# A change to a kernel

A Trainium2 kernel in raw Bass. Each change is traced through the code before it is run; then its result is given, and at the end why.

## The inputs

From the reference program:

~~~python
kernel_name = 'mk_flamingo_gated_d4_seqx_r8_7a48c4'
~~~

The reference program's inputs, by name, type and shape:

~~~text
x: float32 [8, 128, 128]
ctx_1024: float32 [8, 77, 128]
mask_Bx1xS2_ik0: int32 [8, 1, 77]
mask_Bx1xSxS2_ik1: int32 [8, 1, 128, 77]
g_xattn: float32 [4]
g_ffn: float32 [4]
L0_xattn_Wu: float32 [128, 32]
L0_xattn_Wv: float32 [128, 32]
L0_ffn_gate_w: float32 [8, 128]
L0_ffn_wg: float32 [8, 128, 176]
L0_ffn_wu: float32 [8, 128, 176]
L0_ffn_wd: float32 [8, 176, 128]
L0_ffn_swg: float32 [128, 352]
L0_ffn_swu: float32 [128, 352]
L0_ffn_swd: float32 [352, 128]
L1_xattn_Wq: float32 [128, 128]
L1_xattn_bq: float32 [128]
L1_ffn_ln_g: float32 [128]
L1_ffn_ln_b: float32 [128]
L1_ffn_router_w: float32 [128, 8]
L1_ffn_up_W: float32 [8, 128, 512]
L1_ffn_up_b: float32 [8, 512]
L1_ffn_down_W: float32 [8, 512, 128]
L1_ffn_down_b: float32 [8, 128]
L1_ffn_spec0_W: float32 [2, 512, 512]
L1_ffn_spec0_b: float32 [2, 512]
L1_ffn_ln0_g: float32 [2, 512]
L1_ffn_ln0_b: float32 [2, 512]
L1_ffn_spec1a_W: float32 [2, 512, 256]
L1_ffn_spec1a_b: float32 [2, 256]
L1_ffn_spec1b_W: float32 [2, 256, 512]
L1_ffn_spec1b_b: float32 [2, 512]
L1_ffn_ln1_g: float32 [2, 512]
L1_ffn_ln1_b: float32 [2, 512]
L1_ffn_spec2_W: float32 [2, 512, 512]
L1_ffn_spec2_b: float32 [2, 512]
L2_xattn_W: float32 [128, 256]
L2_xattn_b: float32 [128]
L2_ffn_w_gate: float32 [352, 128]
L2_ffn_w_up: float32 [352, 128]
L2_ffn_w_down: float32 [128, 352]
L3_xattn_Wq: float32 [8, 8]
L3_xattn_Wk: float32 [8, 8]
L3_xattn_Wv: float32 [8, 8]
L3_xattn_Wo: float32 [128, 128]
L3_xattn_bo: float32 [128]
L3_ffn_router_w: float32 [128, 8]
L3_ffn_router_b: float32 [8]
L3_ffn_w1: float32 [8, 128, 512]
L3_ffn_b1: float32 [8, 512]
L3_ffn_w2: float32 [8, 512, 128]
L3_ffn_b2: float32 [8, 128]
~~~

## The kernel

This version passes the check below. Parts that the changes do not touch are left out, as marked.

~~~python
import numpy as np
import concourse.bass as bass
from concourse import mybir
from contextlib import ExitStack
B, S, D = 8, 128, 128
T = B * S
KC = 77
NH, DK = 16, 8
R0 = 32
E = 8
HALF = 512
TH = HALF // S
I0 = 176
# ... lines 14 to 16 left out
QB = 16
EPS = 1e-5
MASKED = -1.0e30
RAWCOLS, WCOLS = 3072, 6144
# ... lines 21 to 26 stand in the diff
    for n in range(max(len(x) + i for i, x in enumerate(lists))):
        for i, x in enumerate(lists):
            if 0 <= n - i < len(x):
                out.append(x[n - i])
    return out
def plan():
    areas = []
    at = dict(raw=0)
    def area(unit, kind, base, cols, rows=128):
        raw = at["raw"] if at["raw"] + cols <= RAWCOLS else 0
        at["raw"] = raw + cols
        areas.append(dict(unit=unit, kind=kind, base=base, cols=cols, rows=rows, raw=raw, n=len(areas)))
# ... lines 39 to 59 left out
        return dict(kind=kind, layer=layer, e=e, h=h, i=i, unit=unit, **more)
    def strips(unit, kinds=None):
        out = []
        for a in areas:
            if a["unit"] == unit and (kinds is None or a["kind"] in kinds):
                n = -(-a["cols"] // HALF)
                for k in range(n):
                    c0, c1 = a["cols"] * k // n, a["cols"] * (k + 1) // n
                    out.append(dict(kind="split", layer=None, unit=unit, area=a, c0=c0, c1=c1, last=k == n - 1))
        return out
    def group(kind, layer, e, h, n, **more):
        return [piece(kind, layer, e, h, i, **more) for i in range(n)]
    route = lambda: [dict(kind="route", part=k) for k in range(5)]
# ... lines 73 to 89 stand in the diff
        g = group("down", layer, e, h, 4, buf=buf)
        turned = [piece("wgt", layer, e, k, 0) for k in range(2)]
        spread = lambda h: [piece("spread", layer, e, h, 0)]
# ... lines 93 to 97 left out
    def with_weighing(order):
        out, seen, due = [], set(), []
        for s in order:
# ... lines 101 to 106 left out
            elif due and s["kind"] in JOBS:
                s = due.pop(0)
                out.append(piece("weigh", s["layer"], s["e"], s["h"], 0))
        return out + [piece("weigh", s["layer"], s["e"], s["h"], 0) for s in due]
# ... lines 111 to 117 stand in the diff
        nxt = up(e + 1, 0) if e + 1 < E else []
        if e + 1 >= E:
            new = []
        elif e % 4 == 2:
            new = strips(E0P + e + 1)
        elif e % 4 == 3:
            new = strips(E0P + e + 1, ("up", "down"))
        else:
            new = strips(E0P + e + 1)
        if e % 4 == 2 and e + 2 < E:
            new = new + strips(E0P + e + 2, ("inner",))
        q = []
# ... lines 130 to 136 stand in the diff
            o += weave(spec("turn", 1, 4, buf=3, hi="act"), down(e, 0), nxt[:2])
            o += weave(nxt[2:], down(e, 1))
        elif e % 4 == 1:
# ... lines 140 to 153 left out
    for n in range(len(x) + 2):
# ... lines 155 to 158 left out
        more = strips(E0P + E + n // 2 + 2) if n % 2 == 0 and n // 2 + 2 < E else []
# ... lines 160 to 162 left out
    for layer in (1, 3):
        order[layer] = with_weighing(order[layer])
# ... lines 165 to 167 left out
    for layer in (0, 1, 3):
# ... lines 169 to 216 left out
def program(nc, a, out):
# ... lines 218 to 220 left out
    BEFORE, ORDER, READERS, SLOT_FREE, AREAS = plan()
    NRING = len(RING)
    LAST0, LAST1, LAST3 = ORDER[0][-1], ORDER[1][-1], ORDER[3][-1]
    def group(ring, g):
        return ring[:, (g % 3) * GH * KC:(g % 3 + 1) * GH * KC]
    def area_source(r):
        u, kind = r["unit"], r["kind"]
# ... lines 228 to 235 left out
        layer, e = (1, u - E0P) if u < E0P + E else (3, u - E0P - E)
# ... lines 237 to 255 left out
    with ctx:
# ... lines 257 to 260 left out
        X = sb("X", [128, B, D])
        XN = sb("XN", [128, B, D])
        XT = sb("XT", [128, T])
# ... lines 264 to 267 left out
        CT = sb("CT", [128, B * KC])
# ... lines 269 to 280 left out
        G = sb("G", [128, 4, HALF])
        turned_at = nc.sbuf_base
        SN = sb("SN", [128, 2, 4 * HALF])
        XM = nc.alloc_sbuf_tensor_at("XM", [128, B, D], fp32, offset=turned_at + 4 * 2 * NH * KC)
# ... lines 285 to 287 left out
        BDK = nc.alloc_sbuf_tensor_at("BDK", [128, 2, NH * KC], fp32, offset=turned_at)
        HID = [(H1h[:, 0, :], H1l[:, 0, :]), (H1h[:, 1, :], H1l[:, 1, :]),
               (H2h[:, 0, :], H2l[:, 0, :]), (H2h[:, 1, :], H2l[:, 1, :])]
# ... lines 291 to 305 stand in the diff
        QC = ATT[:, 1024:2048]
        QD = ATT[:, 2048:3072]
        XQ = ATT2[:, 0:T]
# ... lines 309 to 311 left out
        ident = sb("ident", [128, 128])
# ... lines 313 to 322 left out
        WQ1 = sb("WQ1", [128, D])
        BQ1 = sb("BQ1", [128, 1])
        LNG = sb("LNG", [128, 2])
# ... lines 326 to 364 left out
        QS = sb("QS", [128, 2, 64])
        PS = [ctx.enter_context(nc.psum_tensor(f"PS{i}", [128, HALF], fp32)) for i in range(8)]
        in_x, in_ctx, in_first, in_small = sem("in_x"), sem("in_ctx"), sem("in_first"), sem("in_small")
# ... lines 368 to 374 left out
        var_ready, rstd_ready, xn_ready = sem("var_ready"), sem("rstd_ready"), sem("xn_ready")
        xnt_full, xt_ready = sem("xnt_full"), sem("xt_ready")
        xth_ready, xtl_ready = sem("xth_ready"), sem("xtl_ready")
# ... lines 378 to 381 left out
        q_full, q_ready = sem("q_full"), sem("q_ready")
# ... lines 383 to 385 left out
        bdk_ready, s_full, sub_done, exp_done = sem("bdk_ready"), sem("s_full"), sem("sub_done"), sem("exp_done")
        pt_full, pt_act, pt_dve, o_full, o_done = sem("pt_full"), sem("pt_act"), sem("pt_dve"), sem("o_full"), sem("o_done")
# ... lines 388 to 393 left out
        y0_full, y0_copied, y_turned = sem("y0_full"), sem("y0_copied"), sem("y_turned")
# ... lines 395 to 397 left out
        split_done, down_full, down_free = sem("split_done"), sem("down_full"), sem("down_free")
# ... lines 399 to 405 left out
        def copied_out(g):
            return (pt_dve, g // NG + 1) if g % NG == NG - 1 else (pt_act, (NG - 1) * (g // NG) + g % NG + 1)
# ... lines 408 to 418 left out
        def weights(r, c0, c1, rows=None):
# ... lines 420 to 427 left out
        SMALL = [
# ... lines 429 to 449 left out
        SMALL_IN = 16 * len(SMALL)
# ... lines 451 to 484 left out
        def _(pool):
# ... lines 486 to 506 left out
            def rstd(*steps):
                for k in steps:
                    h = NORM_HALF[k]
                    c = slice(TH * h, TH * h + TH)
                    pool.wait_ge(var_ready, k + 1)
                    g.tensor_tensor(RSTD[:, c], VE[:, c], MHALF[:, c], ALU.pow).then_inc(rstd_ready, 1)
# ... lines 513 to 516 left out
                g.tensor_tensor(lo, RAW[0:r["rows"], r["raw"] + s["c0"]:r["raw"] + s["c1"]], hi.bitcast(fp32),
                                ALU.subtract).then_inc(lo_done, 1)
# ... lines 519 to 533 left out
            def prepare(layer):
                for s in BEFORE[layer]:
                    low_part(s)
            def head_keys(layer, kt, some):
                first = 0 if layer == 1 else B
                for b in some:
                    b += first
                    if b >= 2:
                        pool.wait_ge(s_full, NG * (b - 1))
                    keys = kt[:, (b - first) * KC:(b - first + 1) * KC].rearrange("p (o k) -> p o k", o=1)
                    heads = HM[:, :].rearrange("p (h o) -> p h o", o=1)
                    g.tensor_tensor(BDK[:, b % 2, :].rearrange("p (h k) -> p h k", h=NH),
                                    keys.to_broadcast([128, NH, KC]), heads.to_broadcast([128, NH, KC]),
                                    ALU.mult).then_inc(bdk_ready, 1)
# ... lines 548 to 555 left out
            step(g.memset(V1[:, :, :], 1.0))
            g.tensor_copy(V1[:, :, :].rearrange("k b (h d) -> k b h d", h=NH)[:, :, :, 0:DK],
                          CTX[:, :, :].rearrange("k b (h d) -> k b h d", h=NH)).then_inc(v1_ready, 1)
# ... lines 559 to 568 stand in the diff
            mixture(1)
            rstd(10, 11)
            prepare(3)
# ... lines 572 to 579 left out
        def _(act):
            s = nc.scalar
            for dst, src in FIRST:
# ... lines 583 to 609 stand in the diff
                    if kind == "wgt":
                        act.wait_ge(ring_full, j + 1)
                        copy(WGT[:, h * HALF:(h + 1) * HALF], bank[0:96, :]).then_inc(act_freed, 1)
                    elif kind == "spread":
# ... lines 614 to 617 left out
                        copy(WB[:, (d % 2) * HALF:(d % 2 + 1) * HALF], bank[:, :]).then_inc(act_freed, 1)
                    elif kind == "gate_up":
# ... lines 620 to 623 left out
                        s.activation(G[:, k % 4, 0:2 * I0], bank[:, 0:2 * I0], ACT.Silu).then_inc(act_freed, 1)
                    elif kind == "turn0":
                        act.wait_ge(ring_full, j + 1)
                        rows = 128 if i < 2 else 2 * I0 - 256
                        copy(HID[s_["buf"]][0][0:rows, i * HALF:(i + 1) * HALF], bank[0:rows, :]).then_inc(act_high, 1)
                    else:
# ... lines 630 to 633 left out
                        scale = 1.0
                        if layer == 3:
                            func, bias = ACT.Relu, FB3[:, 4 * e + i:4 * e + i + 1]
                        elif kind == "up":
                            func, bias = ACT.Gelu, UB1[:, 4 * e + i:4 * e + i + 1]
                        elif kind == "spec1a":
                            func, bias = ACT.Gelu, SB1[:, 2 * (e // 4) + i:2 * (e // 4) + i + 1]
                        elif kind == "spec2":
                            func, bias = ACT.Gelu, SB1[:, 4 + 4 * (e // 4) + i:5 + 4 * (e // 4) + i]
                        else:
                            at = 8 * (e % 4) + 4 * (e // 4) + i
                            func = ACT.Gelu if e % 4 == 0 else ACT.Identity
                            scale, bias = LG1[:, at:at + 1], LB1[:, at:at + 1]
                        last = s.activation(G[:, k % 4, :], bank[:, :], func, bias=bias, scale=scale)
                        if s_["hi"] == "act":
                            last = s.activation(HID[s_["buf"]][0][:, i * HALF:(i + 1) * HALF], bank[:, :], func,
                                                bias=bias, scale=scale)
                        last.then_inc(act_freed, 1)
            def attention(first, scale):
                g0 = first * NG
                for i in range(B * NG + EVAC_LAG):
# ... lines 655 to 661 stand in the diff
                        if i >= 3:
                            act.wait_ge(pt_full, g - 2)
# ... lines 664 to 669 stand in the diff
            for i in range(2):
                act.wait_ge(ctxt_full, i + 1)
                copy(CT[:, i * 4 * KC:(i + 1) * 4 * KC], PS[4 + i][:, 0:4 * KC]).then_inc(ct_ready, 1)
            act.wait_ge(in_first, 16 * len(FIRST))
            s.activation(TG[:, :], GB[:, :], ACT.Tanh).then_inc(tg_ready, 1)
            for i in range(2):
                act.wait_ge(a0_up, i + 1)
                copy(VP0[:, i * 4 * KC:(i + 1) * 4 * KC], PS[2 + i][0:R0, 0:4 * KC]).then_inc(a0_upc, 1)
            turned(0)
            for i in range(2):
                act.wait_ge(a0_up, i + 3)
                copy(U0T[:, i * HALF:(i + 1) * HALF], PS[i][0:R0, :]).then_inc(a0_upc, 1)
            for i in range(2):
                act.wait_ge(a0_sub, i + 1)
                c = slice(i * 4 * KC, (i + 1) * 4 * KC)
                s.activation(PB[:, c], SUB[:, c], ACT.Exp, scale=float(R0) ** -0.5).then_inc(a0_exp, 1)
            for i in range(2):
                act.wait_ge(a0_pt, i + 1)
                copy(PT[:, i * HALF:(i + 1) * HALF], PS[6 + i][0:KC, :]).then_inc(a0_ptc, 1)
            def gate(n):
                act.wait_ge(dif_ready, n + 1)
# ... lines 691 to 706 stand in the diff
                copy(K3T[:, i * 4 * KC:(i + 1) * 4 * KC], PS[2 + i][:, 0:4 * KC]).then_inc(k3_ready, 1)
            for i in range(2):
                act.wait_ge(v3_full, i + 1)
# ... lines 710 to 730 left out
            for p in range(B // 2):
                if p + 1 < B // 2:
                    silu(p + 1)
                for t in (2 * p, 2 * p + 1):
                    m = 3 * S * (t % 2)
                    act.wait_ge(f2_t, t + 1)
                    copy(HQT[:, m:m + 2 * S], PS[4 + t % 2][:, 0:2 * S])
                    copy(HQT[0:I2 - 256, m + 2 * S:m + 3 * S], PS[4 + t % 2][0:I2 - 256, 2 * S:3 * S]).then_inc(f2_tc, 1)
# ... lines 739 to 745 stand in the diff
            mixture(2, 3)
        @block.vector
        def _(dve):
# ... lines 749 to 755 left out
            def now(ins):
                step(ins)
                settle()
            def tg(i):
                return TG[:, i:i + 1]
            def moments(h, src):
                for t in range(TH * h, TH * h + TH):
                    step(v.bn_stats(ST[:, t, :], src[:, t, :]))
            def variances(n, h):
                settle()
                for t in range(TH * h, TH * h + TH):
                    step(v.bn_aggr(MV[:, t, :], ST[:, t, :]))
                settle()
                c = slice(TH * h, TH * h + TH)
                v.tensor_scalar(VE[:, c], MV[:, c, 1], EPS, None, ALU.add).then_inc(var_ready, 1)
            def stats(n, h, src):
                moments(h, src)
                variances(n, h)
            def scaled(n, h, src, dst):
                dve.wait_ge(rstd_ready, NORM_STEP[n, h] + 1)
                for t in range(TH * h, TH * h + TH):
                    v.tensor_scalar(dst[:, t, :], src[:, t, :], MV[:, t, 0:1], RSTD[:, t:t + 1],
                                    ALU.subtract, ALU.mult).then_inc(xn_ready, 1)
            def norm(n, src, dst, arrive=None):
                for h in range(2):
                    if arrive:
                        arrive(h)
                    stats(n, h, src)
                for h in range(2):
                    scaled(n, h, src, dst)
            def low_of_xt(n, halves=range(2)):
                for h in halves:
                    dve.wait_ge(xth_ready, 2 * n + h + 1)
                    c = slice(h * HALF, (h + 1) * HALF)
                    v.tensor_tensor(XTl[:, c], XT[:, c], XTh[:, c].bitcast(fp32), ALU.subtract).then_inc(xtl_ready, 1)
            def high_part(s):
                r = s["area"]
                if s["strip"] == r["first"]:
                    dve.wait_ge(loaded[r["n"]], 16 * len(area_loads(r)))
                    if r["after_unit"] is not None:
                        unit_used(dve, r["after_unit"])
                hi, _ = weights(r, s["c0"], s["c1"])
                v.tensor_copy(hi, RAW[0:r["rows"], r["raw"] + s["c0"]:r["raw"] + s["c1"]]).then_inc(hi_done, 1)
            def prepare(layer):
                for s in BEFORE[layer]:
                    high_part(s)
# ... lines 802 to 853 left out
            def mixture(n, layer):
# ... lines 855 to 887 left out
                for s in ORDER[layer]:
                    kind, i, j = s["kind"], s.get("i"), s["job"]
                    h, e = s.get("h"), s.get("e")
                    ready, late = late, []
# ... lines 892 to 899 left out
                    elif kind == "gate_up":
                        bank = ring_bank(layer, j + 1)
# ... lines 902 to 905 left out
                        if e == 0:
                            parts = [(0, 2 * I0, tg(4))]
                        else:
                            x = t * E + 2 * e - 2
# ... lines 910 to 916 stand in the diff
                        bank = ring_bank(layer, j)
                        rows = 128 if i < 2 else 2 * I0 - 256
                        hi, lo = (m[0:rows, i * HALF:(i + 1) * HALF] for m in HID[s["buf"]])
                        dve.wait_ge(act_high, s["hid"])
                        v.tensor_tensor(lo, bank[0:rows, :], hi.bitcast(fp32), ALU.subtract).then_inc(split_done, 1)
                    elif kind in ("up", "spec1a", "spec2", "turn"):
                        hi, lo = (m[:, i * HALF:(i + 1) * HALF] for m in HID[s["buf"]])
                        full = G[:, s["g"] % 4, :]
# ... lines 925 to 927 left out
                        v.tensor_tensor(lo, full, hi.bitcast(fp32), ALU.subtract).then_inc(split_done, 1)
                    elif kind in ("spec0", "spec1b"):
                        tile_stats(s)
                        late = [s]
                        if i == TH - 1:
                            for m in ready:
                                tile_scale(m)
# ... lines 935 to 944 stand in the diff
                    now(v.tensor_tensor(stream(h), PS[6 + h][:, :], stream(h), ALU.add))
                return arrive
            def gated(full, bank, gain):
                def arrive(h):
                    dve.wait_ge(full, h + 1)
                    now(v.scalar_tensor_tensor(stream(h), PS[bank + h][:, :], gain, stream(h), ALU.mult, ALU.add))
                return arrive
            def stream_plus_norm(h):
                xn = XN[:, TH * h:TH * h + TH, :].rearrange("p b d -> p (b d)")
                return v.scalar_tensor_tensor(stream(h), xn, tg(5), stream(h), ALU.mult, ALU.add)
            def first_half_normed(i):
# ... lines 956 to 961 left out
                elif i == 6:
                    dve.wait_ge(xn_ready, TH * (NORM_STEP[3, 0] + 1))
# ... lines 964 to 970 left out
            def attention(first, layer):
                g0 = first * NG
                def bank(g):
                    return PS[g % 3][:, 0:GH * KC].rearrange("p (h k) -> p h k", h=GH)
                def peak(g):
                    dve.wait_ge(s_full, g + 1)
                    v.tensor_reduce(MX[:, (g % 4) * GH:(g % 4 + 1) * GH], bank(g), AX.X, ALU.max).then_inc(max_done, 1)
                def below(g):
# ... lines 979 to 981 left out
                    top = MX[:, (g % 4) * GH:(g % 4 + 1) * GH].rearrange("p (h o) -> p h o", o=1)
                    v.tensor_tensor(group(SUB, g).rearrange("p (h k) -> p h k", h=GH), bank(g),
# ... lines 984 to 990 stand in the diff
                    now(v.reciprocal(RC[:, :], o[:, :, DK]))
                    t = b - first
# ... lines 993 to 999 left out
                    v.tensor_tensor(dst.rearrange("p (h d) -> p h d", h=NH), o[:, :, 0:DK],
                                    rc[:, :].rearrange("p (h o) -> p h o", o=1).to_broadcast([128, NH, DK]),
                                    ALU.mult).then_inc(o_done, 1)
                    if layer == 1:
                        dve.wait_ge(o_done, b + 1)
                        step(v.tensor_tensor(X[:, t, :], X[:, t, :], TMP, ALU.add))
                for i in range(B * NG + WEIGH_LAG):
# ... lines 1007 to 1014 left out
                    g = g0 + i - WEIGH_LAG + 1
                    if g >= g0 and g % NG == NG - 1:
                        weighted(g // NG)
# ... lines 1018 to 1023 stand in the diff
                nb = n // QB
                p = slice(0, parts)
# ... lines 1026 to 1036 left out
            def scaled_back(dst, n, parts=128, scratch=None):
# ... lines 1038 to 1041 left out
                scale = QS[p, 0, 0:nb].rearrange("p (b o) -> p b o", o=1).to_broadcast([parts, nb, QB])
# ... lines 1043 to 1086 left out
            def weighted_values(h):
                dve.wait_ge(a0_o, h + 1)
                for t in range(TH):
                    b = TH * h + t
                    step(v.scalar_tensor_tensor(X[:, b, :], PS[h][:, t * D:(t + 1) * D], RC[:, b:b + 1], X[:, b, :],
                                                ALU.mult, ALU.add))
                settle()
# ... lines 1094 to 1109 stand in the diff
                                       WQK[:, m * DK:(m + 1) * DK].rearrange("p (o e) -> p o e", o=1).to_broadcast([128, NH, DK]),
                                       HM[:, :].rearrange("p (h o) -> p h o", o=1).to_broadcast([128, NH, DK]), ALU.mult)
# ... lines 1112 to 1121 left out
            for h in range(2):
                dve.wait_ge(xn_ready, 6 * B + TH * (h + 1))
# ... lines 1124 to 1155 left out
            for h in range(2):
                dve.wait_ge(y_turned, 4 + h + 1)
                v.tensor_tensor(stream(h), PS[6 + h][:, :], stream(h), ALU.add).then_inc(x_done, 1)
        @block.tensor
        def _(pe):
            t_ = nc.tensor
            def mm(o, l, r, start=True, stop=True):
                return t_.matmul(o, l, r, start=start, stop=stop)
            def mm3(o, l, r, start, stop):
                mm(o, l[0], r[0], start, False)
                mm(o, l[0], r[1], False, False)
                return mm(o, l[1], r[0], False, stop)
# ... lines 1168 to 1180 stand in the diff
                for t in range(B):
                    if t % TH == 0:
                        pe.wait_ge(xt_ready, 2 * k + t // TH + 1)
                    last = mm(PS[4][:, t * E:(t + 1) * E], XT[:, t * S:(t + 1) * S], w)
                last.then_inc(logit_full, 1)
            def mixture(n, layer, first_xtl):
                start = ORDER[layer][0]["job"]
                def ring(j):
# ... lines 1189 to 1203 stand in the diff
                    x = (XTh[:, h * HALF:(h + 1) * HALF], XTl[:, h * HALF:(h + 1) * HALF])
                    def cols(pair, c0, n, p=128):
                        return tuple(m[0:p, c0:c0 + n] for m in pair)
                    def use(kind):
                        r = area_of(u, kind)
                        if i == 0:
                            pe.wait_ge(lo_done, r["ready"])
                        return r
                    if kind == "gate_up":
                        if i == 0:
                            pe.wait_ge(xtl_ready, first_xtl + h + 1)
                        xt = cols(x, i * S, S)
                        for m, name in enumerate(("gate", "up")):
                            w = weights(use(name), 0, 2 * I0)
                            mm3(ring(j + m)[:, 0:2 * I0], xt, w, True, True).then_inc(ring_full, 1)
                    elif kind == "turn0":
                        rows = 128 if i < 2 else 2 * I0 - 256
                        if i == 0:
                            pe.wait_ge(dve_freed, max(m["dve"] for m in ORDER[0] if m["kind"] == "gate_up"
                                                      and m["e"] == e and m["h"] == h))
# ... lines 1224 to 1230 stand in the diff
                            use("down")
                            use("down_rest")
                        pe.wait_ge(split_done, hidden_ready(u, h, ("turn0",), i))
                        rows = 128 if i < 2 else 2 * I0 - 256
                        w = weights(area_of(u, "down"), i * D, (i + 1) * D) if i < 2 else weights(area_of(u, "down_rest"), 0, D)
                        first, last = e == 0 and i == 0, e == E0P - 1 and i == 2
                        ins = mm3(PS[4 + h][:, :], w, cols(HID[s["buf"]], i * HALF, HALF, rows), first, last)
                        if last:
                            ins.then_inc(y0_full, 1)
                    elif kind == "up":
                        w = weights(use("up"), i * 128, (i + 1) * 128)
                        pe.wait_ge(xtl_ready, first_xtl + h + 1)
                        mm3(ring(j)[:, :], w, x, True, True).then_inc(ring_full, 1)
                    elif kind in ("spec1a", "spec2"):
                        width = F2 if kind == "spec1a" else F1
                        r = use("inner")
                        o = ring(j)
                        for f in range(4):
                            if i == 0:
                                pe.wait_ge(split_done, hidden_ready(u, h, ("up",), f))
                            at = f * width + i * 128
# ... lines 1252 to 1291 left out
                    elif kind == "down":
                        r = use("down")
                        d = s["down"] if i == 3 else s["down"] + 1
                        kinds = ("up",) if layer == 3 or e % 4 == 3 else ("spec2", "turn")
                        pe.wait_ge(split_done, hidden_ready(u, h, kinds, i))
# ... lines 1297 to 1301 left out
                        last = mm3(PS[4 + d % 2][:, :], weights(r, i * D, (i + 1) * D), cols(HID[s["buf"]], i * HALF, HALF),
                                   i == 0, i == 3)
                        if i == 3:
# ... lines 1305 to 1313 stand in the diff
                        last.then_inc(y_turned, 1)
            def attention(first, mb):
                g0 = first * NG
                def scores(g):
                    b, t = g // NG, g // NG - first
                    if g % NG == 0:
                        pe.wait_ge(bdk_ready, b + 1)
                    if g - g0 >= 3:
# ... lines 1322 to 1336 stand in the diff
                    b, t = g // NG, g // NG - first
                    pe.wait_ge(*copied_out(g))
                    if g % NG == 0 and t >= 2:
                        pe.wait_ge(o_done, b - 1)
                    for m in range(GH):
                        h = (g % NG) * GH + m
                        c = slice(h * (DK + 1), (h + 1) * (DK + 1))
                        at = (g % 3) * HALF + m * S
                        last = mm(PS[6 + b % 2][:, c], PT[:, at:at + S], V1[:, t, c])
# ... lines 1346 to 1355 stand in the diff
                        values(g0 + i - VALUE_LAG)
                    if first and i == B * NG + 1:
                        pe.wait_ge(sub_done, g0 + B * NG - 2)
                        heads_turned(0, PS[2])
                    if i >= B * NG + 2:
                        pe.wait_ge(sub_done, g0 + B * NG)
# ... lines 1362 to 1367 stand in the diff
                    b = TH * h + t
                    last = t_.transpose(bank[:, t * S:(t + 1) * S], ON[:, b * D:(b + 1) * D], ident[:, :])
# ... lines 1370 to 1388 left out
            for i in range(2):
                pe.wait_ge(ct_ready, i + 1)
                mm(PS[2 + i][0:R0, 0:4 * KC], Wv[:, :], CT[:, i * 4 * KC:(i + 1) * 4 * KC]).then_inc(a0_up, 1)
            turn(0, *normed(0, XN))
            for i in range(2):
                pe.wait_ge(xt_ready, i + 1)
                mm(PS[i][0:R0, :], Wu[:, :], XT[:, i * HALF:(i + 1) * HALF]).then_inc(a0_up, 1)
# ... lines 1396 to 1409 left out
                    last.then_inc(a0_o, 1)
            keep_clock(8)
# ... lines 1412 to 1430 stand in the diff
            pe.wait_ge(bd3_ready, 1)
            for i in range(2):
                mm(PS[2 + i][:, 0:4 * KC], BD3[:, 1, :], CT[:, i * 4 * KC:(i + 1) * 4 * KC]).then_inc(k3_full, 1)
# ... lines 1434 to 1477 left out
            for p in range(B // 2):
                if p + 1 < B // 2:
                    up2(p + 1)
                if p == 0:
                    pe.wait_ge(xt_ready, 12)
# ... lines 1483 to 1489 left out
                for t in (2 * p, 2 * p + 1):
                    pe.wait_ge(f2_tc, t + 1)
                    for c in range(3):
                        k = min(128, I2 - 128 * c)
                        at = 3 * S * (t % 2) + c * S
# ... lines 1495 to 1498 left out
            turn(6, *normed(7, XN))
            for i in range(2):
# ... lines 1501 to 1507 stand in the diff
            keep_clock(8)
            turn(7, *normed(8, XN), halves=(0,))
# ... lines 1510 to 1512 left out
GH = 4
NG = NH // GH
NORM_STEP = {(n, h): 2 * n + h for n in range(9) for h in range(2)}
# ... lines 1516 to 1558 left out
~~~

## The check

Each version is built for the chip and then run in the instruction-level simulator with its race detector on. The run must end, and the outputs must be finite and agree with the reference within bounds. A version can fail by a data race, a semaphore race, a deadlock, NaN or inf, wrong values, a read of memory that it has not written, or a refusal by the build. The simulator fills memory that was never written with NaN and refuses most reads of bytes that still belong to an earlier tile.

## Change 1, to the kernel above

~~~diff
--- before.py
+++ after.py
@@ -21,6 +21,8 @@
 E0P = 5
 U0COLS = 4 * I0 + 3 * D
 RING = (0, 1, 2, 3, 6, 7)
+HELD = ("y_copy", "y_back", "y_sum", "y_stats", "y_scale", "x_turn", "x_copy", "q_up", "q_copy",
+        "late_scale", "late_stats", "late_norm")
 JOBS = ("up", "spec0", "spec1a", "spec1b", "spec2", "turn", "wgt", "spread")
 def weave(*lists):
     out = []
@@ -73,17 +75,29 @@
     second = [dict(kind="second")]
     order = {0: [], 1: [], 3: []}
     before = {0: strips(0), 1: strips(E0P), 3: strips(E0P + E) + strips(E0P + E + 1)}
-    x = [(p, h) for p in range(E0P) for h in range(2)]
+    x = [(0, 0), (0, 1)] + [(p, h) for h in range(2) for p in range(1, E0P)]
+    chain = lambda *kinds: [dict(kind=k) for k in kinds]
     for n in range(len(x) + 2):
-        a = group("gate_up", 0, *x[n], TH) if n < len(x) else []
-        b = group("turn0", 0, *x[n - 1], 3, buf=(n - 1) % 4) if 1 <= n <= len(x) else []
+        a = group("gate_up", 0, *x[n], TH, slot=n % 2) if n < len(x) else []
+        b = group("turn0", 0, *x[n - 1], 3, buf=(n - 1) % 4, slot=(n - 1) % 2) if 1 <= n <= len(x) else []
         c = group("down0", 0, *x[n - 2], 3, buf=(n - 2) % 4) if n >= 2 else []
-        more = strips(n // 2 + 1) if n % 2 == 0 and n // 2 + 1 < E0P else []
+        more = strips(n + 1) if n + 1 < E0P else []
         if n == 0:
             k = route()
             order[0] += k[0:1] + a[0:2] + k[1:2] + a[2:3] + k[2:3] + a[3:4] + k[3:4] + more
         elif n == 1:
-            order[0] += a[0:1] + k[4:5] + weave(a[1:], b, c)
+            order[0] += a[0:1] + k[4:5] + weave(a[1:], b, c, more)
+        elif n == E0P + 2:
+            order[0] += weave(a, b, c) + chain("y_copy")
+        elif n == E0P + 3:
+            u = weave(a, b, c)
+            order[0] += u[:3] + chain("y_back") + u[3:6] + chain("y_sum") + u[6:8] + chain("y_stats") + u[8:]
+        elif n == E0P + 4:
+            u = weave(a, b, c)
+            order[0] += u[:4] + chain("y_scale") + u[4:8] + chain("x_turn", "x_copy") + u[8:]
+        elif n == E0P + 5:
+            u = weave(a, b, c)
+            order[0] += u[:2] + chain("q_up", "q_copy") + u[2:]
         else:
             order[0] += weave(a, b, c, more)
     def down_of(layer, e, h, buf):
@@ -111,7 +125,8 @@
     up = lambda e, h: group("up", 1, e, h, 4, buf=h + (2 if e % 4 == 3 else 0), hi="act")
     down = lambda e, h: down_of(1, e, h, h + 2)
     o = order[1]
-    o += up(0, 0) + second
+    u, s = up(0, 0), group("spec0", 1, 0, 0, TH)
+    o += u[0:1] + chain("late_scale") + u[1:2] + chain("late_stats") + u[2:4] + chain("late_norm") + s[0:2] + second
     wq = [dict(kind="quantise", layer=1, i=i) for i in range(7)]
     for e in range(E):
         spec = lambda kind, h, n, **m: group(kind, 1, e, h, n, **m)
@@ -130,7 +145,7 @@
         if e in (2, 6):
             q, wq = wq[:4], wq[4:]
         if e % 4 == 0:
-            o += weave(spec("spec0", 0, TH), up(e, 1), new[:4])
+            o += weave(s[2:] if e == 0 else spec("spec0", 0, TH), up(e, 1), new[:4])
             k = route() if e == 0 else []
             o += k[0:1]
             o += weave(spec("spec0", 1, TH), spec("turn", 0, 4, buf=2, hi="act"), new[4:], k[1:])
@@ -291,15 +306,15 @@
         ATT = over("ATT", 0, [128, 8 * HALF])
         ATT3 = over("ATT3", 1, [128, 8 * HALF])
         ATT2 = over("ATT2", 2, [128, 8 * HALF])
-        QT = ATT[:, 0:T]
-        SUB = ATT[:, 1024:1024 + NH * KC]
-        PB = ATT[:, 2304:2304 + NH * KC]
+        QT = [ATT[:, 3 * HALF:4 * HALF], ATT[:, 7 * HALF:8 * HALF]]
+        SUB = ATT[:, 0:NH * KC]
+        PB = ATT[:, 4 * HALF:4 * HALF + NH * KC]
         PT = ATT2[0:KC, 0:NH * S]
         ON = ATT2[:, 2048:3072]
         TMP = ATT3[:, 0:D]
         ONT = ATT3[:, 1024:2048]
         K3T = ATT3[:, 2048:2048 + B * KC]
-        U0T = ATT[0:R0, 0:T]
+        U0T = ATT2[0:R0, 2048:2048 + T]
         VP0 = ATT3[0:R0, 0:B * KC]
         CSB = ATT2[:, 0:T]
         QA = ATT[:, 0:T]
@@ -559,10 +574,13 @@
             rstd(2, 3)
             mixture(0)
             pool.wait_ge(ct_ready, 2)
-            rstd(4, 5)
+            rstd(4)
+            pool.wait_ge(split_done, LAST0["hid"])
             head_keys(1, CT, range(2))
+            rstd(5)
+            head_keys(1, CT, range(2, TH + 1))
             prepare(1)
-            head_keys(1, CT, range(2, B - 1))
+            head_keys(1, CT, range(TH + 1, B - 1))
             rstd(6)
             head_keys(1, CT, range(B - 1, B))
             rstd(7, 8, 9)
@@ -583,27 +601,41 @@
                 act.dma_start(dst, src).then_inc(in_first, 16)
             def copy(o, i):
                 return s.activation(o, i, ACT.Copy)
-            def turned(k, split=False, affine=False, halves=range(2)):
+            def turned(k, split=False, affine=False, halves=range(2), bank=None):
                 for h in halves:
+                    full = PS[6 + h] if bank is None else bank
                     act.wait_ge(xnt_full, 2 * k + h + 1)
                     c = slice(h * HALF, (h + 1) * HALF)
                     for d, ready in ((XT[:, c], xt_ready), (XTh[:, c], xth_ready))[0:1 + split]:
                         if affine:
-                            last = s.activation(d, PS[6 + h][:, :], ACT.Identity, scale=LNG[:, 0:1], bias=LNG[:, 1:2])
+                            last = s.activation(d, full[:, :], ACT.Identity, scale=LNG[:, 0:1], bias=LNG[:, 1:2])
                         else:
-                            last = copy(d, PS[6 + h][:, :])
+                            last = copy(d, full[:, :])
                         last.then_inc(ready, 1)
+            def y0_out(h):
+                act.wait_ge(y0_full, h + 1)
+                copy(XT[:, h * HALF:(h + 1) * HALF], PS[4 + h][:, :]).then_inc(y0_copied, 1)
+            def queries(h, bank):
+                act.wait_ge(in_small, SMALL_IN)
+                act.wait_ge(q_full, h + 1)
+                s.activation(QT[h], bank[:, :], ACT.Identity, bias=BQ1[:, 0:1]).then_inc(q_ready, 1)
             def mixture(n, layer):
                 for s_ in ORDER[layer]:
                     kind = s_["kind"]
-                    if kind in ("split", "quantise", "down", "down0", "spec0", "spec1b", "weigh"):
+                    if kind in ("split", "quantise", "down", "down0", "spec0", "spec1b", "weigh") or kind in HELD:
+                        if kind == "y_copy":
+                            y0_out(0)
+                        elif kind == "x_copy":
+                            turned(2, halves=(0,), bank=PS[4])
+                        elif kind == "q_copy":
+                            queries(0, PS[4])
                         continue
                     if kind == "route":
                         if s_["part"] == 0:
                             gate(n)
                         continue
                     if kind == "second":
-                        turned(3 if layer == 1 else 7, split=True, affine=layer == 1, halves=(1,))
+                        turned(3 if layer == 1 else 7, split=True, affine=layer == 1, halves=(1,), bank=PS[5])
                         continue
                     e, h, i, j = s_["e"], s_["h"], s_["i"], s_["job"]
                     bank = ring_bank(layer, j)
@@ -655,7 +687,7 @@
                     g = g0 + i - EVAC_LAG
                     if g >= g0 and g % NG != NG - 1:
                         act.wait_ge(pt_full, g + 1)
-                        copy(PT[:, (g % 3) * HALF:(g % 3 + 1) * HALF], PS[3 + g % 3][0:KC, :]).then_inc(pt_act, 1)
+                        copy(PT[:, (g % 3) * HALF:(g % 3 + 1) * HALF], PS[3 + g % 2][0:KC, :]).then_inc(pt_act, 1)
                     g = g0 + i
                     if i < B * NG:
                         act.wait_ge(sub_done, g + 1)
@@ -664,6 +696,12 @@
                         s.activation(group(PB, g), group(SUB, g), ACT.Exp, scale=scale).then_inc(exp_done, 1)
                     if first and i == B * NG + 1:
                         heads_turned(0, PS[2])
+                    if not first and i == 8:
+                        turned(2, halves=(1,), bank=PS[5])
+                    if not first and i == 10:
+                        queries(1, PS[5])
+                    if not first and i == B * NG + 1:
+                        turned(3, split=True, affine=True, halves=(0,), bank=PS[5])
             def heads_turned(h, bank):
                 act.wait_ge(ont_full, h + 1)
                 copy(ONT[:, h * HALF:(h + 1) * HALF], bank[:, :]).then_inc(ont_ready, 1)
@@ -691,16 +729,8 @@
                 s.activation(RT[:, 1, :], RT[:, 0, :], ACT.Exp).then_inc(gate_exp, 1)
             turned(1, split=True)
             mixture(0, 0)
-            for i in range(2):
-                act.wait_ge(y0_full, i + 1)
-                copy(XT[:, i * HALF:(i + 1) * HALF], PS[4 + i][:, :]).then_inc(y0_copied, 1)
-            turned(2)
-            act.wait_ge(in_small, SMALL_IN)
-            for i in range(2):
-                act.wait_ge(q_full, i + 1)
-                s.activation(QT[:, i * HALF:(i + 1) * HALF], PS[i][:, :], ACT.Identity, bias=BQ1[:, 0:1]).then_inc(q_ready, 1)
+            y0_out(1)
             attention(0, float(DK) ** -0.5)
-            turned(3, split=True, affine=True, halves=(0,))
             mixture(1, 1)
             for i in range(2):
                 act.wait_ge(k3_full, i + 1)
@@ -739,7 +769,7 @@
             turned(6)
             for i in range(2):
                 act.wait_ge(q_full, i + 3)
-                copy(QT[:, i * HALF:(i + 1) * HALF], PS[i][:, :]).then_inc(q_ready, 1)
+                copy(QT[i], PS[i][:, :]).then_inc(q_ready, 1)
             attention(B, float(D) ** -0.5)
             heads_turned(1, PS[0])
             turned(7, split=True, halves=(0,))
@@ -910,7 +940,7 @@
                             parts = [(m * I0, I0, WG[:, x + m:x + m + 1]) for m in range(2)]
                         for at, width, w in parts:
                             c = slice(at, at + width)
-                            last = v.scalar_tensor_tensor(SN[:, h, i * 2 * I0 + at:i * 2 * I0 + at + width],
+                            last = v.scalar_tensor_tensor(SN[:, s["slot"], i * 2 * I0 + at:i * 2 * I0 + at + width],
                                                           bank[:, c], w, G[:, k % 4, c], ALU.mult, ALU.mult)
                         last.then_inc(dve_freed, 1)
                     elif kind == "turn0":
@@ -935,10 +965,38 @@
                             ready, late = [s], []
                     elif kind == "weigh":
                         weigh(s)
+                    elif kind == "y_sum":
+                        y0_summed(0, PS[4])
+                    elif kind == "y_stats":
+                        stats(2, 0, X)
+                    elif kind == "y_scale":
+                        scaled(2, 0, X, XN)
+                    elif kind == "late_scale":
+                        scaled(3, 1, X, XN)
+                    elif kind == "late_stats":
+                        dve.wait_ge(xn_ready, TH * (NORM_STEP[3, 1] + 1))
+                        stats(4, 1, XN)
+                    elif kind == "late_norm":
+                        scaled(4, 1, XN, XM)
+                        now(stream_plus_norm(1))
                     for m in ready:
                         tile_scale(m)
             def stream(h):
                 return X[:, TH * h:TH * h + TH, :].rearrange("p b d -> p (b d)")
+            def y0_summed(h, bank):
+                dve.wait_ge(y_turned, h + 1)
+                now(v.tensor_tensor(stream(h), bank[:, :], stream(h), ALU.add))
+            def second_half_normed(i):
+                if i == 2:
+                    y0_summed(1, PS[5])
+                elif i == 3:
+                    moments(1, X)
+                elif i == 4:
+                    variances(2, 1)
+                elif i == 6:
+                    scaled(2, 1, X, XN)
+                elif 10 <= i < 10 + len(BEFORE[1]):
+                    high_part(BEFORE[1][i - 10])
             def summed(n):
                 def arrive(h):
                     dve.wait_ge(y_turned, 2 * n + h + 1)
@@ -984,7 +1042,7 @@
                                     top.to_broadcast([128, GH, KC]), ALU.subtract).then_inc(sub_done, 1)
                 def evacuate(g):
                     dve.wait_ge(pt_full, g + 1)
-                    v.tensor_copy(PT[:, (g % 3) * HALF:(g % 3 + 1) * HALF], PS[3 + g % 3][0:KC, :]).then_inc(pt_dve, 1)
+                    v.tensor_copy(PT[:, (g % 3) * HALF:(g % 3 + 1) * HALF], PS[3 + g % 2][0:KC, :]).then_inc(pt_dve, 1)
                 def weighted(b):
                     dve.wait_ge(o_full, b + 1)
                     o = PS[6 + b % 2][:, 0:NH * (DK + 1)].rearrange("p (h d) -> p h d", h=NH)
@@ -1018,6 +1076,7 @@
                         if layer == 1 and g // NG - first < 4:
                             bias_row(g // NG - first)
                     if layer == 1:
+                        second_half_normed(i)
                         first_half_normed(i - (TH * NG + WEIGH_LAG - 2))
                 settle()
             def quantise(src, n, parts=128, scratch=None):
@@ -1094,16 +1153,9 @@
             norm(1, X, XN, weighted_values)
             low_of_xt(0)
             mixture(0, 0)
-            norm(2, X, XN, summed(0))
-            prepare(1)
             attention(0, 1)
+            low_of_xt(1, (0,))
             stats(3, 1, X)
-            low_of_xt(1, (0,))
-            scaled(3, 1, X, XN)
-            dve.wait_ge(xn_ready, TH * (NORM_STEP[3, 1] + 1))
-            stats(4, 1, XN)
-            scaled(4, 1, XN, XM)
-            now(stream_plus_norm(1))
             mixture(1, 1)
             for m in range(3):
                 last = v.tensor_tensor(BD3[:, m, :].rearrange("p (h e) -> p h e", h=NH),
@@ -1168,13 +1220,24 @@
             def keep_clock(n, bank=PS[5]):
                 for _ in range(n):
                     mm(bank[:, :], identb[:, :], MB1[:, 0:HALF])
-            def turn(k, src, ready, halves=range(2)):
+            def turn(k, src, ready, halves=range(2), bank=None):
                 for h in halves:
+                    full = PS[6 + h] if bank is None else bank
                     for t in range(TH):
                         i = TH * h + t
                         ready(i)
-                        last = t_.transpose(PS[6 + h][:, t * S:(t + 1) * S], src(i), ident[:, :])
+                        last = t_.transpose(full[:, t * S:(t + 1) * S], src(i), ident[:, :])
                     last.then_inc(xnt_full, 1)
+            def y0_back(h, bank):
+                pe.wait_ge(y0_copied, h + 1)
+                for t in range(TH):
+                    at = h * HALF + t * S
+                    last = t_.transpose(bank[:, t * D:(t + 1) * D], XT[:, at:at + S], ident[:, :])
+                last.then_inc(y_turned, 1)
+            def queries(h, bank):
+                pe.wait_ge(in_small, SMALL_IN)
+                pe.wait_ge(xt_ready, 4 + h + 1)
+                mm(bank[:, :], WQ1[:, :], XT[:, h * HALF:(h + 1) * HALF]).then_inc(q_full, 1)
             def normed(n, buf):
                 return lambda i: buf[:, i, :], lambda i: pe.wait_ge(xn_ready, TH * NORM_STEP[n, i // TH] + i % TH + 1)
             def logits(n, w, k):
@@ -1189,15 +1252,24 @@
                     if j >= start + NRING:
                         pe.wait_ge(*reader(j - NRING))
                     elif RING[j - start] >= 6:
-                        pe.wait_ge(xth_ready, first_xtl + RING[j - start] - 5)
+                        if layer == 0:
+                            pe.wait_ge(xth_ready, first_xtl + RING[j - start] - 5)
+                        else:
+                            pe.wait_ge(o_done, (B if layer == 1 else 2 * B) + RING[j - start] - 7)
                     return ring_bank(layer, j)
                 for s in ORDER[layer]:
                     kind = s["kind"]
-                    if kind in ("split", "quantise", "route", "weigh"):
+                    if kind in ("split", "quantise", "route", "weigh") or kind in HELD:
+                        if kind == "y_back":
+                            y0_back(0, PS[4])
+                        elif kind == "x_turn":
+                            turn(2, *normed(2, XN), halves=(0,), bank=PS[4])
+                        elif kind == "q_up":
+                            queries(0, PS[4])
                         continue
                     if kind == "second":
                         k, src, w = (3, normed(4, XM), RW1) if layer == 1 else (7, normed(8, XN), RW3)
-                        turn(k, *src, halves=(1,))
+                        turn(k, *src, halves=(1,), bank=PS[5])
                         logits(n, w[:, :], k)
                         continue
                     e, h, i, j, u = s["e"], s["h"], s["i"], s["job"], s["unit"]
@@ -1224,7 +1296,7 @@
                         o = ring(j)
                         for t in range(TH):
                             at = t * 2 * I0 + i * 128
-                            last = t_.transpose(o[0:rows, t * S:(t + 1) * S], SN[:, h, at:at + rows], ident[:, :])
+                            last = t_.transpose(o[0:rows, t * S:(t + 1) * S], SN[:, s["slot"], at:at + rows], ident[:, :])
                         last.then_inc(ring_full, 1)
                     elif kind == "down0":
                         if i == 0:
@@ -1305,9 +1377,7 @@
                             last.then_inc(down_full, 1)
             def turn_back(n):
                 for b in range(B):
-                    if n == 0:
-                        pe.wait_ge(y0_copied, b // TH + 1)
-                    elif b % TH == 0:
+                    if b % TH == 0:
                         pe.wait_ge(y_added, (LAST1 if n == 1 else LAST3)["add"] - 1 + b // TH)
                     last = t_.transpose(PS[6 + b // TH][:, (b % TH) * D:(b % TH + 1) * D], XT[:, b * S:(b + 1) * S], ident[:, :])
                     if b % TH == TH - 1:
@@ -1322,15 +1392,17 @@
                         pe.wait_ge(sub_done, g - 2)
                     o = PS[g % 3][:, 0:GH * KC]
                     c = (g % NG) * GH * KC
-                    mm(o, QT[:, t * S:(t + 1) * S], BDK[:, b % 2, c:c + GH * KC], True, False)
+                    if g % NG == 0 and t % TH == 0:
+                        pe.wait_ge(q_ready, 2 * (first > 0) + t // TH + 1)
+                    mm(o, QT[t // TH][:, (t % TH) * S:(t % TH + 1) * S], BDK[:, b % 2, c:c + GH * KC], True, False)
                     mask = mb[:, t * KC:(t + 1) * KC].rearrange("p (o k) -> p o k", o=1).to_broadcast([128, GH, KC])
                     mm(o.rearrange("p (h k) -> p h k", h=GH), identb[:, :], mask, False, True).then_inc(s_full, 1)
                 def transposes(g):
                     pe.wait_ge(exp_done, g + 1)
-                    if g - g0 >= 3:
-                        pe.wait_ge(*copied_out(g - 3))
+                    if g - g0 >= 2:
+                        pe.wait_ge(*copied_out(g - 2))
                     for m in range(GH):
-                        last = t_.transpose(PS[3 + g % 3][0:KC, m * S:(m + 1) * S],
+                        last = t_.transpose(PS[3 + g % 2][0:KC, m * S:(m + 1) * S],
                                             group(PB, g)[:, m * KC:(m + 1) * KC], ident[:, :])
                     last.then_inc(pt_full, 1)
                 def values(g):
@@ -1346,10 +1418,12 @@
                     if g % NG == NG - 1:
                         last.then_inc(o_full, 1)
                 for i in range(B * NG + VALUE_LAG):
+                    if not first:
+                        second_half(i)
                     if i < B * NG:
                         scores(g0 + i)
                     if i < TURN_LAG:
-                        keep_clock(3)
+                        keep_clock(3, PS[7])
                     if g0 <= g0 + i - TURN_LAG < g0 + B * NG:
                         transposes(g0 + i - TURN_LAG)
                     if i >= VALUE_LAG:
@@ -1362,6 +1436,15 @@
                         keep_clock(2, PS[1])
                 if first:
                     projected(0)
+            def second_half(i):
+                if i == 1:
+                    y0_back(1, PS[5])
+                elif i == 9:
+                    turn(2, *normed(2, XN), halves=(1,), bank=PS[5])
+                elif i == 12:
+                    queries(1, PS[5])
+                elif i == B * NG + 2:
+                    turn(3, *normed(4, XM), halves=(0,), bank=PS[5])
             def heads_turned(h, bank):
                 pe.wait_ge(o_done, B + TH * (h + 1))
                 for t in range(TH):
@@ -1412,19 +1495,8 @@
             turn(1, *normed(1, XN))
             logits(0, GW0[:, :], 1)
             mixture(0, 0, 0)
-            pe.wait_ge(split_done, LAST0["hid"])
-            turn_back(0)
-            keep_clock(16)
-            turn(2, *normed(2, XN))
-            pe.wait_ge(in_small, SMALL_IN)
-            for i in range(2):
-                pe.wait_ge(xt_ready, 4 + i + 1)
-                mm(PS[i][:, :], WQ1[:, :], XT[:, i * HALF:(i + 1) * HALF]).then_inc(q_full, 1)
             pe.wait_ge(v1_ready, 1)
-            pe.wait_ge(q_ready, 2)
             attention(0, MB1)
-            pe.wait_ge(o_done, B - 1)
-            turn(3, *normed(4, XM), halves=(0,))
             mixture(1, 1, 2)
             pe.wait_ge(act_freed, LAST1["act"])
             turn_back(1)
@@ -1501,7 +1573,6 @@
                 pe.wait_ge(xt_ready, 12 + i + 1)
                 mm(PS[i][:, :], BD3[:, 0, :], XT[:, i * HALF:(i + 1) * HALF]).then_inc(q_full, 1)
             pe.wait_ge(v3_ready, 2)
-            pe.wait_ge(q_ready, 4)
             attention(B, MB3)
             heads_turned(1, PS[0])
             projected(1)
~~~

### Trace

1. Hunks in order.
 - `HELD`: twelve new list kinds.
 - `plan`, layer 0: order becomes (0,0),(0,1),(1..4,0),(1..4,1); SN `slot=n%2`; strips at `n+1`; held steps at n=7..10.
 - Layer 1: `late_*` and two `spec0` pieces go before `second`.
 - Buffers: QT split in two; SUB, PB, U0T moved.
 - Pool: split rstd(4)/(5), new `split_done` wait, `head_keys` 2..4 before `prepare(1)`.
 - ACT, DVE, PE: first-half y copy, turn, sum, norm and query move into mixture 0; the second-half turn, sum, norm and query into attention(0), in PS[5].
 - Transposed probabilities use PS[3], PS[4]; `keep_clock` in attention uses PS[7].
 - `second` uses PS[5]; ring banks 6/7 wait on `o_done` in layers 1 and 3; `q_ready` waits move into `scores`.

2. SN slots. Gate_up n writes slot n%2, last read by the turn0 of n-2. Group n-1 contains that turn0, and the DVE's `dve.wait_ge(act_high, s["hid"])` there follows ACT's `ring_full` wait. DVE reaches group n only afterwards, so the old slot has been read. Closed.

3. Resident weights. Units 1..4 must now live together from n=3 to n=8. `U0COLS = 4 * I0 + 3 * D` = 704+384 = 1088; five units take 5440 columns, within `WCOLS` 6144. The assignment of bases is left out. Strips for units 1..4 come at n=0..3, and the first use of unit 1 is n=2: they arrive in time.

4. Accumulation. (4,0) is index 5, so its down0 is in group 7; `y_copy` follows it. `last = e == E0P - 1 and i == 2` gives `y0_full` 1 there and 2 at index 9 in group 11. PS[4] and PS[5] hold separate groups, so no start clears the other.

5. First-half chain. ACT copies PS[4] to XT (`y0_copied` 1), PE turns it back into PS[4] (`y_turned` 1), DVE adds it and raises `var_ready` to 5. Pool does rstd(4), step 4, after its mixture work, whose strips ended by n=3. DVE `scaled(2,0)` waits `rstd_ready` 5. PE waits `xn_ready` 17..20 before rewriting PS[4], after DVE's read. `xnt_full` 5, `xt_ready` 5, then `q_full` 1 and `q_ready` 1. Each bank write follows the preceding read. Does any wait look forward in its list? Each producer stands before its consumer. Slices `u[:4]` and `u[4:8]` cover ten entries at n=8 and n=9.

6. Overlays. SUB ends at 1232, below QT[0] at 1536..2047; PB runs 2048..3279, below QT[1] at 3584..4095. The names and sizes printed point to ATT lying over the high HID buffers, though `over` is left out. Turn0 uses three HALF columns of each four, so both QT gaps are then untouched by layer 0. U0T at ATT2 2048..3071 clears PT, which ends at 2047, and is read before mixture 0.

7. Is BDK, which lies over SN, written too early? Pool now waits `split_done` for `LAST0["hid"]`; order 0 still ends with down0, as before. Turn0 transposes have completed by then. XM lies after BDK: 9856+4096 = 13952 of SN's 16384 bytes.

8. PE loses its own `split_done` wait before attention. The last down0 waits for the final turn0 split, which DVE reaches after all earlier ring reads, and ACT's reads precede those. Thus PS[0..3], PS[6], PS[7] are free for scores, transposes and the clock matmuls. PS[4] is free because `scores` waits `q_ready` 1 first.

9. Attention(0), second half. PE i=1 waits `y0_copied` 2; DVE i=2 waits `y_turned` 2 and adds PS[5]; i=4 raises `var_ready` to 6; Pool rstd(5) follows keys 0,1, which need no `s_full`. DVE i=6 scales. PE i=9 turns into PS[5], ACT at the end of i=8 copies it, PE i=12 queries, ACT at the end of i=10 reads. `q_ready` 2 is needed only at i=16. X half 1 is changed by attention only from b=4, after these reads.

10. Can ACT at i=10 wait for ever? PE i=11 needs exps already issued and copies of g up to 9-TURN_LAG, plus values at 11-VALUE_LAG. This closes if EVAC_LAG is at most TURN_LAG+1 and VALUE_LAG at least EVAC_LAG+1. The lag constants are left out; consecutive lags 2,3,4 satisfy this, while no printed line contradicts it.

11. Pool `prepare(1)` sits before key 5. Keys through b=4 serve g up to 19. DVE high parts start at i=10, so up to ten strips are supplied before i=20; RAW of 3072 columns suggests fewer. No cycle seen.

12. PE i=34 waits for `normed(4, XM)` half 0 before DVE can finish attention. If its step followed (3,1), this would hang. But DVE performs (4,0) only in `first_half_normed`, before `stats(3, 1, X)`, and `var_ready` counts in that order; the later adjustment of `NORM_STEP` is among left-out lines. The passing counts require (4,0) before (3,1): pool rstd(7) then needs no post-attention work. ACT i=33 waits for that PE turn; its last own copy, g=30, precedes it when EVAC_LAG is 3.

13. Late steps. DVE waits `xth_ready` 3, then raises `var_ready` to 9. `late_scale` uses rstd step 8, `late_stats` raises it to 10, and Pool step 9 answers. The first up pieces need only `xtl_ready` 3 and weights already prepared. PE `second` waits for XM half 1, which follows the `xth_ready` wait, hence ACT's last PS[5] read. PS[4] for logits is free since `values` waited for g=31.

14. Ring banks. Layer 1 waits `o_done` 7 for PS[6] and 8 for PS[7], exactly b=6 and b=7. Layer 3 waits 15 and 16. PS[6] in layer 3 also carries `turn(7, halves=(0,))`; the up pieces' `xtl_ready` wait covers ACT's read through DVE. PS[7] no longer carries `second`. Which bank `projected(1)` uses is left out; the half-one norm wait inside `second` covers a DVE read if no bank-7 job comes before it.

15. `spec0` pieces 0,1 precede `second` and use jobs 4,5. DVE carries `late` into `second`; the loop's end `for m in ready: tile_scale(m)` completes piece 1 if that branch falls through, and the branch lies in left-out lines.

16. No certain fault was found. The riskiest new accesses are the PS[5] reuses and their cross waits in attention; `y0_copied`, `xn_ready`, `xt_ready`, `q_ready` and `xth_ready` order the overwrites. A remaining hang depends on unseen lags or branches. The forecast is a pass.

Verdict before the run: it passes the check (chance of passing: 75 in 100).

### Result

The version failed with a data race.

~~~text
PsumBankConflict: PSUM bank conflict (core 0): Activation READ(PS1) and the earlier PE WRITE(PS1) both use PSUM bank 1, partitions 0-31, and nothing orders them: the earlier instruction is PE instruction #2214 and engine Activation is only synchronized with PE instructions through #2202.
Prior Instruction I-7626 :  PE Matmult out=[dt.float32@PS1_set:[[512, 128], [1, 308]]] in=[dt.bfloat16@MB3_59_set:[[616, 128], [0, 4], [1, 77]], dt.bfloat16@identb_set:[[128, 128], [1, 128]]] start_tensor_calc=False stop_tensor_calc=True tile_size=(128, 128) tile_position=(0, 0)  update:S[s_full]++1
Current Instruction I-1597 : ACT Activation wait:S[q_full]>=4 out=[dt.float32@ATT_52_set+3584:[[4096, 128], [1, 512]]] in=[dt.float32@PS1_set:[[512, 128], [1, 512]], 0, 1, 0] func=ActivationFunctionType.Copy  update:S[q_ready]++1
~~~

## Trying a fix

ACT's READ(PS1) is `copy(QT[i], PS[i][:, :])` for i = 1; its wait is `q_full` 4, its update raises `q_ready` to 4. The earlier PE WRITE(PS1), #2214, is a mask matmul with `MB3`, so it belongs to `attention(B, MB3)`. There g0 = 32, and `PS[g % 3]` is `PS[1]` first at g = 34, then 37 and 40. The changed `scores` waits for `q_ready` 3 at t = 0 and for 4 only at t = 4, g = 48. With 3 only the copy out of `PS[0]` is known to be done. The change set this off by deleting `pe.wait_ge(q_ready, 4)`: its half-by-half waits suit layer 1, whose queries lie in `PS[4]` and `PS[5]`. A repair must place both query copies before any score matmul of layer 3, which the deleted wait does. Layer 1 scores never enter `PS[5]`, so the split wait can stay there.

~~~diff
--- before.py
+++ after.py
@@ -1574,4 +1574,5 @@
                 mm(PS[i][:, :], BD3[:, 0, :], XT[:, i * HALF:(i + 1) * HALF]).then_inc(q_full, 1)
             pe.wait_ge(v3_ready, 2)
+            pe.wait_ge(q_ready, 4)
             attention(B, MB3)
             heads_turned(1, PS[0])
~~~

PE then issues no layer 3 score until ACT has read both `PS[0]` and `PS[1]`. ACT makes those copies before its own attention loop and needs only `q_full` 3 and 4, already issued by PE, so no cycle arises and no count changes. The later waits in `scores` become redundant there. The remaining risk is a hidden fault in mixture 3, where `second` now uses `PS[5]` and the first jobs in banks 6 and 7 wait on `o_done`; the printed order appears to cover both. Chance of passing: 82 in 100.

The patched version passed the check.

The pass confirms that the restored wait removes the race, and no second fault showed; the patched version was not run on a chip. The patch cures the fault and keeps the rest of the change. Its cause says "before any score matmul of layer 3", but `PS[1]` needs the second copy only before g = 34. So the patch also holds g = 32 and 33 for that copy, which the fault does not require.

## Why change 1 failed

The rule comes from the code and the message: one engine may not rewrite a PSUM bank, in a 32-partition quadrant that another engine reads, until something orders the write after the earlier read. Before the change, `pe.wait_ge(q_ready, 4)` ahead of `attention(B, MB3)` gave that order for both banks. The `sub_done` wait in `scores` starts only at g = 35.

A chip is exposed too: the PSUM page of the Trainium skill says that the hardware does not arbitrate and that colliding reads mostly return wrong data. By the code, a score matmul that lands before the copy would replace the queries in the first 308 columns of PS1. This was not run on a chip.

The trace in hindsight. No step visited the second attention's start. Step 1 recorded "`q_ready` waits move into `scores`", and steps 8 and 9 tested that move for attention(0) only, where the query banks are PS[4] and PS[5]. It was assumed that a wait for the half's `QT` data serves both calls.

The printed lines showed the difference: `mm(PS[i][:, :], BD3[:, 0, :], ...)` fills banks that `scores` writes again as `PS[g % 3]`. With the consecutive lags 2, 3, 4 that step 10 supposed, `transposes` first waits `exp_done` after the scores of i = 2, too late to help.

Step 14 reached layer 3 but checked only the ring banks and the neighbouring `turn`, `second` and `projected` uses. Step 16 then named the PS[5] reuses as the riskiest and otherwise left only hangs open, and its forecast of a pass was wrong. Step 5 also misstates the slices: `u[:4]` and `u[4:8]` belong to n=9 only and cover eight of its ten entries, `u[8:]` takes the other two, and n=8 is cut at 3, 6 and 8. That slip has no part in this fault. The trace named no second fault, and the patched version supports its other closures only in the simulator.

To carry over. When one wait for all halves is split into a wait per half, check every call of the shared routine for the memory that the old wait also released, PSUM banks included, and compute which bank or buffer each early write takes before the later half's wait.
